# A change to a kernel

A Trainium2 kernel in raw Bass. Each change is traced through the code before it is run; then its result is given, and at the end why.

## The inputs

From the reference program:

~~~python
kernel_name = 'mk_flamingo_gated_d2_seqx_r4_423b48'
~~~

The reference program's inputs, by name, type and shape:

~~~text
x: float32 [8, 256, 512]
ctx_2048: float32 [8, 256, 512]
mask_BxS2_bk0: bool [8, 256]
g_xattn: float32 [2]
g_ffn: float32 [2]
L0_xattn_ssm_kernel: float32 [32, 512]
L0_xattn_D: float32 [32]
L0_ffn_w1: float32 [1408, 512]
L0_ffn_w2: float32 [1408, 512]
L0_ffn_w3: float32 [512, 1408]
L1_ffn_w1: float32 [2048, 512]
L1_ffn_w2: float32 [2048, 512]
L1_ffn_w3: float32 [512, 2048]
~~~

## The kernel

This version passes the check below. Parts that the changes do not touch are left out, as marked.

~~~python
from contextlib import ExitStack
import concourse.bass as bass
from concourse import mybir
ALU = mybir.AluOpType
ACT = mybir.ActivationFunctionType
F32 = mybir.dt.float32
BF16 = mybir.dt.bfloat16
FP16 = mybir.dt.float16
U8 = mybir.dt.uint8
AX = mybir.AxisListType
P = 128
MAGIC = 1.5 * 2.0 ** 23
QMAX = 127.0
# ... lines 14 to 16 left out
USCALE = 256.0
GSIZE = 64
def at(v, off, dims):
    return bass.AP(v.tensor, v.offset + off, [v.ap[0]] + dims)
def flamingo_two_layers(nc, xc, cx, ctxt_in, ctx_in, mask, g_xattn, g_ffn, taps_in, dskip, a_w, b_w, out):
    NT = xc.shape[0]
    L = xc.shape[2]
    B, C = ctx_in.shape[0], ctx_in.shape[1]
    H = taps_in.shape[0]
    E = C // H
    LB = L // P
    HALVES = C // P
    FA = a_w.shape[2] // LB
    FB = b_w.shape[2] // LB
    JA, JB = FA // P, FB // P
# ... lines 32 to 37 stand in the diff
    AW = LB * FA
    AC = AW // 4
    BCH = 1024
    NBC = 3 * LB * FB // BCH
    PERW = NBC // 3
    NCB = FB // 512
    NGX, NGH = L // GSIZE, FB // GSIZE
    SC = 1.0 / float(L) ** 0.5
    CA = [(0, 512), (512, 512), (1024, 384)]
    UPA = [(2, 3), (0, 1), (4, 5)]
    CONV_ORDER = (2, 3, 0, 1)
    assert L == 512 and C == 256 and E == 8 and B == 8 and NT == H // G == B * HALVES and FA == 1408 and FB == 2048
    with ExitStack() as ctx:
        def sb(name, shape, dt=F32):
            return ctx.enter_context(nc.sbuf_tensor(name, shape, dt))
        def sem(name):
            return ctx.enter_context(nc.semaphore(name))
        x_sb = sb("x_sb", [P, NT, L])
        ident = sb("ident", [P, P])
        ones = sb("ones", [P, P])
        magic = sb("magic", [P, 2])
        gates = sb("gates", [P, 4])
        ln_bn = sb("ln_bn", [P, 4, 2, 6])
        ln_ag = sb("ln_ag", [P, 4, NT, 2])
# ... lines 62 to 67 stand in the diff
        tot = sb("tot", [P, 8])
        a_mean = sb("a_mean", [P, 4])
        a_inv = sb("a_inv", [P, 4])
        a_down = sb("a_down", [P, 1])
        b_fac = sb("b_fac", [P, 4])
        d_sb = sb("d_sb", [H, 1])
        valid = sb("valid", [P, B])
        sm = sb("a_scalars", [P, 4, 12])
        asm = sb("attention_scalars", [P, 4, 4])
        fb_sm = sb("b_scalars", [P, 2, 8])
        R_A = 0
        R_C = 8448
        R_F = R_C + 8192
        R_B = R_F + 10240
        R_M = R_B + 12288
        SPACE = R_M + 4608
        arena = sb("phase_space", [P, SPACE])
        def view(off, shape, dt=F32):
            n = 1
            for s in shape:
                n *= s
            words = n if dt == F32 else n // 2
            v = arena[:, off:off + words]
            if dt != F32:
                v = v.bitcast(dt)
            if len(shape) == 1:
                return v
            names = "abcd"[:len(shape)]
            return v.rearrange(f"p ({' '.join(names)}) -> p {' '.join(names)}", **dict(zip(names, shape)))
        a_wT = [view(R_A, [LB, FA], BF16), view(R_A + AW // 2, [LB, FA], BF16), view(R_A + AW, [JA, L], BF16)]
        a_flat = [view(R_A + w * AW // 2, [AW], BF16) for w in range(3)]
        kp_sb = view(R_A, [TAP])[0:H, :]
# ... lines 100 to 107 stand in the diff
        res = [view(R_M + 1536 + k * L, [LB, P]) for k in range(3)]
        rt = [view(R_M + 3072 + k * L, [L]) for k in range(2)]
        fa_h = [view(R_F + k * FA, [FA]) for k in range(2)]
        fa_ti = [view(R_F + 2816 + k * FA // 2, [FA], BF16) for k in range(2)]
        fa_hT = [view(R_F + 4224 + k * FA // 2, [JA, P], BF16) for k in range(2)]
        fa_s = [view(R_F + 5632 + k * 512, [512]) for k in range(2)]
        fa_xh = [view(R_F + 6656 + k * L, [L]) for k in range(2)]
        fa_q = [view(R_F + 7680 + k * L, [L]) for k in range(2)]
# ... lines 116 to 132 left out
        fb_xh = [view(R_F + 5120 + k * L, [L]) for k in range(2)]
        fb_gx = [view(R_F + 6144 + k * 4 * NGX, [4, NGX]) for k in range(2)]
# ... lines 135 to 141 left out
        psum = ctx.enter_context(nc.psum_tensor("psum", [P, 8, 512], F32))
        def bank(i):
            return psum[:, i, :]
        def bank4(i):
            return psum[:, i, :].rearrange("p (k c) -> p k c", k=4)
        kpad = nc.dram_tensor("kpad", [H, TAP], F32, kind="Internal").ap()
        x2d = nc.dram_tensor("x_between", [HALVES, B, P, L], F32, kind="Internal").ap()
# ... lines 149 to 157 left out
        s_xl = [sem(f"x_loaded{i}") for i in range(NT)]
        s_cx = [sem(f"context_loaded{i}") for i in range(2)]
        s_tp = [sem(f"toeplitz_loaded{i}") for i in range(2)]
        s_ln = [sem(f"ln_steps{i}") for i in range(4)]
        s_rs = [sem(f"rstd_done{i}") for i in range(4)]
        s_xh = sem("conv_x_normed")
        s_xt = sem("conv_x_transposed")
        s_qc = sem("conv_x_copied")
        s_kv = sem("pairs_ready")
        s_y = sem("conv_summed")
# ... lines 168 to 173 stand in the diff
        s_r0 = sem("residual0_done")
        s_w = [[sem(f"a_weight_loaded{w}_{j}") for j in range(4)] for w in range(3)]
# ... lines 176 to 187 left out
        f_si = sem("a_silu_done")
        f_h = sem("a_h_done")
# ... lines 190 to 215 left out
        t_red = sem("b_sums_reduced")
        t_tot = sem("b_totals")
# ... lines 218 to 223 stand in the diff
        g_lo = sem("g_x_low")
        g_xT = [sem(f"g_x_transposed{i}") for i in range(2)]
# ... lines 226 to 237 left out
        def ln_sums(dve, stage, n):
            nc.vector.bn_stats(ln_bn[:, stage, n % 2, :], x_sb[:, n, :]).then_inc(s_ln[stage], 1)
            dve.wait_ge(s_ln[stage], 4 * n + 1)
            nc.vector.bn_aggr(ln_ag[:, stage, n, :], ln_bn[:, stage, n % 2, :]).then_inc(s_ln[stage], 1)
            dve.wait_ge(s_ln[stage], 4 * n + 2)
            nc.vector.tensor_scalar(ln_ve[:, stage, n:n + 1], ln_ag[:, stage, n, 1:2], LN_EPS, None, ALU.add
                                    ).then_inc(s_ln[stage], 1)
            nc.vector.tensor_scalar(ln_nm[:, stage, n:n + 1], ln_ag[:, stage, n, 0:1], -1.0, None, ALU.mult
                                    ).then_inc(s_ln[stage], 1)
        def ln_root(pool, stage, n):
            pool.wait_ge(s_ln[stage], 4 * n + 4)
            nc.gpsimd.tensor_tensor(ln_rs[:, stage, n:n + 1], ln_ve[:, stage, n:n + 1], neg_half[:, :], ALU.pow
                                    ).then_inc(s_rs[stage], 1)
        def ln_norm(pool, stage, n, dst, s_done):
            pool.wait_ge(s_rs[stage], n + 1)
            nc.gpsimd.tensor_scalar(dst, x_sb[:, n, :], ln_nm[:, stage, n:n + 1], ln_rs[:, stage, n:n + 1],
                                    ALU.add, ALU.mult).then_inc(s_done, 1)
# ... lines 255 to 263 left out
        with nc.Block() as block:
            @block.sync
            def _(sp):
# ... lines 267 to 272 stand in the diff
                def load_toeplitz(n):
                    if n >= 2:
                        sp.wait_ge(s_y, 2 * n - 2)
                    rows = kpad[n * G:n * G + G, :]
                    sp.dma_start(toep[n % 2], bass.AP(rows.tensor, rows.offset, [[1, P], [TAP, G], [1, L]])
                                 ).then_inc(s_tp[n % 2], 16)
                def load_weight(w, j):
                    if w == 2:
                        sp.wait_ge(s_wr, 4)
                        sp.wait_ge(s_ws, 4)
                    sp.dma_start(chunk_of(w_in[w % 2], j, AC), a_w[w][:, j * AC:(j + 1) * AC]).then_inc(s_w[w][j], 16)
                def turn_x(t):
                    sp.wait_ge(f_qi, t + 1)
                    if t >= 4:
                        sp.wait_ge(f_up, 3 * (t - 4) + 3)
                    sp.dma_start_transpose(fa_qT[t % 4], fa_qi[t % 2]).then_inc(f_xT[t % 4], 16)
# ... lines 289 to 293 left out
                def store_between(t):
                    sp.wait_ge(f_r, t + 1)
                    dst = x2d[t // B]
                    sp.dma_start(bass.AP(dst.tensor, dst.offset + (t % B) * 2 * E * L, [[P * L, B], [L, 2 * E], [1, L]]),
                                 x_sb[:, t, :]).then_inc(f_st[t // B], 16)
                def reload(i):
                    if i % B == 0:
                        sp.wait_ge(f_st[i // B], 16 * B)
                    sp.dma_start(x_sb[:, i, :], x2d[i // B, i % B]).then_inc(s_xl[i], 16)
                def load_b(j):
                    if j < 2:
                        sp.wait_ge(s_rt, NT)
                        sp.wait_ge(s_prod, 2 * NT)
                    else:
                        sp.wait_ge(s_ba, j - 1)
                    sp.dma_start(b_in[j % 2], b_w[j // PERW][:, (j % PERW) * BCH:(j % PERW + 1) * BCH]
                                 ).then_inc(s_b[j % 2], 16)
# ... lines 311 to 342 left out
                for t in range(NT + 1):
# ... lines 344 to 349 left out
                    if t == 2:
                        sp.wait_ge(s_r0, NT)
                        sp.dma_start(mask_u8, mask.rearrange("b c -> (b c)").rearrange("(a n) -> a n", a=1)
# ... lines 353 to 373 stand in the diff
                    sp.wait_ge(g_hi, n + 1)
                    sp.wait_ge(g_lo, n + 1)
                    if n >= 2:
                        sp.wait_ge(g_up, n * NCB - NCB)
                    sp.dma_start_transpose(fb_qT[k].rearrange("p a k c -> p (a k) c"),
                                           fb_qp[k].rearrange("p a l -> p (a l)")).then_inc(g_xT[k], 16)
                def fb_turn_hidden(n, half):
                    k = n % 2
                    sp.wait_ge(h_hi, n * 4 + 2 * half + 2)
                    sp.wait_ge(h_lo, n * 4 + 2 * half + 2)
                    if half == 0:
                        if n >= 2:
                            sp.wait_ge(g_dn, n - 1)
                        else:
                            sp.wait_ge(c_r, NT)
                    for part in range(2):
                        sp.dma_start_transpose(fb_hT[k][:, part, half * JB // 2:(half + 1) * JB // 2, :],
# ... lines 391 to 398 stand in the diff
            @block.gpsimd
            def _(pool):
                def pairs(n):
                    k = n % 2
                    pool.wait_ge(s_cx[k], 16 * (n // 2 + 1))
                    if n >= 2:
# ... lines 405 to 415 stand in the diff
                def a_norm(t):
                    ln_root(pool, 1, t)
# ... lines 418 to 420 left out
                def a_integers_x(t):
# ... lines 422 to 424 left out
                    nc.gpsimd.tensor_scalar(fa_qi[t % 2], fa_q[t % 2], -MAGIC, 1.0, ALU.add, ALU.mult).then_inc(f_qi, 1)
                def a_integers_h(t):
# ... lines 427 to 429 left out
                    nc.gpsimd.tensor_scalar(fa_ti[t % 2], fa_h[t % 2], -MAGIC, 1.0, ALU.add, ALU.mult).then_inc(f_ti, 1)
                def c_norm(i):
                    ln_root(pool, 2, i)
# ... lines 433 to 435 left out
                        pool.wait_ge(f_q, NT)
                    ln_norm(pool, 2, i, at_xh[i % 2], c_xh)
# ... lines 438 to 444 stand in the diff
                nc.gpsimd.memset(ones[:, :], 1.0).then_inc(s_const, 1)
                nc.gpsimd.memset(magic[:, 0:1], MAGIC).then_inc(s_const, 1)
                nc.gpsimd.memset(magic[:, 1:2], -MAGIC).then_inc(s_const, 1)
                pool.wait_ge(s_id, 1)
                nc.gpsimd.affine_select(out=ident[:, :], in_=ident[:, :], compare_op=ALU.not_equal, fill=1.0,
# ... lines 450 to 469 stand in the diff
                    if t == 1:
                        add_result(NT - 2)
                    if t == 2:
                        add_result(NT - 1)
# ... lines 474 to 477 left out
                    if t == 4:
                        pool.wait_ge(c_mk, 16)
                        nc.gpsimd.tensor_scalar(at_neg, mask_u8.rearrange("p (b c) -> p b c", b=B), -1.0, -NEG,
                                                ALU.add, ALU.mult).then_inc(c_neg, 1)
                    if t >= NT - 2 and t < NT:
                        c_norm(t - (NT - 2))
                for i in range(NT):
                    if i + 2 < NT:
# ... lines 486 to 492 stand in the diff
                    pool.wait_ge(g_r, n + 1)
                    pool.dma_start(out_t[(n % B) * HALVES + n // B], x_sb[:, n, :]).then_inc(g_st[n % 2], 16)
# ... lines 495 to 497 left out
            def _(pe):
                def turn_q(n):
                    pe.wait_ge(s_xh, n + 1)
                    if n >= 1:
                        pe.wait_ge(s_qc, n)
                    if n >= 2:
                        pe.wait_ge(s_prod, 2 * n - 3)
                    for lb in range(LB):
                        last = nc.tensor.transpose(bank4(0)[:, lb, :], xh_c[n % 2][:, lb * P:lb * P + P], ident[:, :])
                    last.then_inc(s_xt, 1)
                def turn_result(n, to, freed):
                    pe.wait_ge(s_res, 2 * n + 2)
                    pe.wait_ge(s_prod, freed)
                    for lb in range(LB):
                        last = nc.tensor.transpose(bank4(to)[:, lb, :], res[n % 3][:, lb, :], ident[:, :])
# ... lines 513 to 519 stand in the diff
                def conv(n):
# ... lines 521 to 526 stand in the diff
                    for lo in CONV_ORDER:
                        if lo == 0 and n + 1 < NT:
                            pe.wait_ge(s_qc, n + 2)
                        last = conv_block(n, 0, lo)
                    last.then_inc(s_y, 1)
                    if n >= 1:
                        pe.wait_ge(s_prod, 2 * n)
# ... lines 534 to 540 left out
                    for lo in CONV_ORDER:
# ... lines 542 to 545 left out
                        last = conv_block(n, 1, lo)
                    last.then_inc(s_y, 1)
                def a_chunk(t, c):
# ... lines 549 to 555 left out
                    for part in range(2):
                        for kk in range(LB):
                            last = nc.tensor.matmul(bank(UPA[c][part])[:, 0:w], fa_qT[t % 4][:, kk, :],
# ... lines 559 to 561 left out
                def a_down_product(t):
# ... lines 563 to 567 left out
                    for c in range(JA):
                        last = nc.tensor.matmul(bank(6 + t % 2), fa_hT[t % 2][:, c, :], a_wT[2][:, c, :],
                                                start=(c == 0), stop=(c == JA - 1))
                    last.then_inc(f_dn, 1)
                def c_turn_x(i):
# ... lines 573 to 577 left out
                    for lb in range(LB):
                        last = nc.tensor.transpose(bank4(i % 2)[:, lb, :], at_xh[i % 2][:, lb * P:lb * P + P], ident[:, :])
# ... lines 580 to 600 left out
                def readout(i):
# ... lines 602 to 607 left out
                    for c in range(HALVES):
                        last = nc.tensor.matmul(bank(5 + i % 2), at_pT[i % 2][:, c, :], at_mem[i % B][:, c, :],
                                                start=(c == 0), stop=(c == HALVES - 1))
                    last.then_inc(c_ro, 1)
                def b_chunk(n, c):
# ... lines 613 to 622 left out
                    for w in range(2):
                        for kk in range(2 * LB):
                            last = nc.tensor.matmul(bank(2 * (m % 3) + w), fb_qT[n % 2][:, kk % 2, kk // 2, :],
# ... lines 626 to 628 left out
                def b_down(n):
# ... lines 630 to 636 left out
                    for half in range(2):
                        pe.wait_ge(h_T[k][half], 32 * (n // 2 + 1))
                        for c in range(half * JB // 2, (half + 1) * JB // 2):
                            for part in range(2):
                                last = nc.tensor.matmul(bank(6 + k), fb_hT[k][:, part, c, :], b_wT[2][:, c, :],
# ... lines 642 to 661 left out
                for i in range(NT):
# ... lines 663 to 666 left out
                        c_turn_x(i + 1)
                    if i == 1:
# ... lines 669 to 675 stand in the diff
                pe.wait_ge(s_bs, NBC)
                b_chunk(0, 0)
# ... lines 678 to 690 left out
            def _(act):
                def copy_q(n):
                    act.wait_ge(s_xt, n + 1)
                    if n >= 2:
                        act.wait_ge(s_prod, 2 * n - 2)
                    src = bank(0)
                    dst = q_ext[n % 2].rearrange("p g c -> p (g c)")
                    nc.scalar.activation(at(dst, 0, [[384, G], [EX, LB * B], [1, E]]),
# ... lines 699 to 704 stand in the diff
                        act.wait_ge(s_r0, n - 1)
                    nc.scalar.activation(rt[n % 2], bank(bk), ACT.Copy, scale=gates[:, 0:1]).then_inc(s_re, 1)
# ... lines 707 to 710 left out
                def ternary(w, j):
# ... lines 712 to 717 left out
                    nc.scalar.activation(chunk_of(a_flat[w], j, AC), src, ACT.Sign, bias=magic[:, 1:2]).then_inc(s_ws, 1)
                def a_round_x(t):
# ... lines 720 to 722 left out
                    nc.scalar.activation(fa_q[t % 2], fa_xh[t % 2], ACT.Identity, bias=magic[:, 0:1],
                                         scale=sm[:, t % 4, 2:3]).then_inc(f_q, 1)
                def a_silu(t, c):
# ... lines 726 to 732 left out
                    nc.scalar.activation(fa_s[m % 2][:, 0:w], bank(UPA[c][0])[:, 0:w], ACT.Silu,
                                         scale=sm[:, t % 4, 3:4]).then_inc(f_si, 1)
                def a_round_h(t):
                    act.wait_ge(f_hs, 4 * t + 3)
                    nc.scalar.activation(fa_h[t % 2], fa_h[t % 2], ACT.Identity, bias=magic[:, 0:1],
                                         scale=sm[:, t % 4, 7:8]).then_inc(f_t, 1)
                def sign_b(j):
                    act.wait_ge(s_b[j % 2], 16 * (j // 2 + 1))
                    nc.scalar.activation(chunk_of(b_flat, j, BCH), b_in[j % 2], ACT.Sign).then_inc(s_bs, 1)
                    act.wait_ge(s_bs, j + 1)
                    nc.scalar.activation(b_in[j % 2], b_in[j % 2], ACT.Abs,
                                         accum_out=b_abs[:, j // PERW, j % PERW:j % PERW + 1]).then_inc(s_ba, 1)
# ... lines 745 to 751 left out
                def softmax(i):
# ... lines 753 to 756 left out
                    nc.scalar.activation(at_p[i % 4], at_v[i % 4], ACT.Exp, bias=asm[:, i % 4, 0:1],
                                         accum_out=asm[:, i % 4, 1:2]).then_inc(c_ex, 1)
                def copy_p(i):
                    act.wait_ge(c_pt, i + 1)
                    if i >= 2:
# ... lines 762 to 768 stand in the diff
                    if n >= 2:
                        act.wait_ge(g_xT[n % 2], 16 * (n // 2))
                    nc.scalar.activation(fb_qp[n % 2][:, 0, :], fb_q[n % 2], ACT.Copy).then_inc(g_hi, 1)
                act.dma_start(kp_sb, taps_in).then_inc(s_kin, 16)
                act.dma_start(d_sb[:, :], dskip.rearrange("(h a) -> h a", a=1)).then_inc(s_dk, 16)
                act.dma_start(gates[:, 0:2], g_xattn.rearrange("(a n) -> a n", a=1).to_broadcast([P, 2])
                              ).then_inc(s_gate, 16)
                act.dma_start(gates[:, 2:4], g_ffn.rearrange("(a n) -> a n", a=1).to_broadcast([P, 2])
                              ).then_inc(s_gate, 16)
                act.wait_ge(s_dadd, 1)
# ... lines 779 to 784 stand in the diff
                act.wait_ge(s_kpad, 16)
# ... lines 786 to 791 stand in the diff
                        for j in range(4):
                            if ABS_STEP[w, j] == n:
# ... lines 794 to 798 left out
                for t in range(NT):
# ... lines 800 to 808 left out
                    if t >= 3:
                        sign_b(t - 3)
# ... lines 811 to 813 left out
                for i in range(NT):
                    softmax(i)
                    if i >= 1:
                        copy_p(i - 1)
# ... lines 818 to 834 stand in the diff
                                         ).then_inc(g_si, 1)
                def round_h(n, half):
                    act.wait_ge(h_x, n * 10 + 9 + half)
                    cols = fb_t[n % 2][:, half * FB // 2:(half + 1) * FB // 2]
                    nc.scalar.activation(cols, cols, ACT.Identity, bias=magic[:, 0:1]).then_inc(h_q, 1)
# ... lines 840 to 844 left out
                                         ACT.Copy).then_inc(h_hi, 1)
                copy_p(NT - 1)
# ... lines 847 to 853 stand in the diff
                        round_h(n, half)
                    for g in range(4):
# ... lines 856 to 897 stand in the diff
                                            ALU.mult, ALU.max).then_inc(s_mean, 1)
                def a_stats(t):
                    dve.wait_ge(s_r0, t + 1)
                    ln_sums(dve, 1, t)
                def a_scale_x(t):
# ... lines 903 to 907 left out
                    nc.vector.tensor_scalar(sm[:, k, 1:2], sm[:, k, 0:1], TINY, 1.0 / QMAX, ALU.max, ALU.mult
# ... lines 909 to 911 left out
                    nc.vector.tensor_scalar(sm[:, k, 3:5], a_mean[:, 0:2], sm[:, k, 1:2], None, ALU.mult
                                            ).then_inc(f_xs, 1)
                def a_product(t, c):
                    c0, w = CA[c]
                    m = 3 * t + c
                    dve.wait_ge(f_si, m + 1)
                    if t >= 2 and c == 0:
                        dve.wait_ge(f_ti, t - 1)
                    nc.vector.scalar_tensor_tensor(fa_h[t % 2][:, c0:c0 + w], bank(UPA[c][1])[:, 0:w], sm[:, t % 4, 4:5],
                                                   fa_s[m % 2][:, 0:w], ALU.mult, ALU.mult).then_inc(f_h, 1)
                def a_scale_h(t):
# ... lines 923 to 927 left out
                    nc.vector.tensor_scalar(sm[:, k, 6:7], sm[:, k, 5:6], TINY, 1.0 / QMAX, ALU.max, ALU.mult
# ... lines 929 to 931 left out
                    nc.vector.tensor_tensor(sm[:, k, 8:9], sm[:, k, 6:7], a_down[:, :], ALU.mult).then_inc(f_hs, 1)
                def a_residual(t):
                    dve.wait_ge(f_dn, t + 1)
                    dve.wait_ge(f_hs, 4 * t + 4)
                    nc.vector.scalar_tensor_tensor(x_sb[:, t, :], bank(6 + t % 2), sm[:, t % 4, 8:9], x_sb[:, t, :],
                                                   ALU.mult, ALU.add).then_inc(f_r, 1)
# ... lines 938 to 964 left out
                def group_scales(src, gx, sm_k, s_steps, base):
                    nc.vector.tensor_reduce(gx[:, 0, :], grouped(src), AX.X, ALU.max, apply_absolute_value=True
                                            ).then_inc(s_steps, 1)
                    dve.wait_ge(s_steps, base + 1)
                    nc.vector.tensor_scalar(gx[:, 1, :], gx[:, 0, :], TINY, None, ALU.max).then_inc(s_steps, 1)
                    dve.wait_ge(s_steps, base + 2)
                    nc.vector.reciprocal(gx[:, 2, :], gx[:, 1, :]).then_inc(s_steps, 1)
                    nc.vector.tensor_reduce(sm_k[0], gx[:, 1, :], AX.X, ALU.max).then_inc(s_steps, 1)
                    dve.wait_ge(s_steps, base + 3)
                    nc.vector.tensor_scalar(gx[:, 2, :], gx[:, 2, :], QMAX, None, ALU.mult).then_inc(s_steps, 1)
                    dve.wait_ge(s_steps, base + 4)
                    nc.vector.reciprocal(sm_k[1], sm_k[0]).then_inc(s_steps, 1)
                    dve.wait_ge(s_steps, base + 6)
                    nc.vector.tensor_scalar(gx[:, 3, :], gx[:, 1, :], sm_k[1], USCALE, ALU.mult, ALU.mult
                                            ).then_inc(s_steps, 1)
# ... lines 980 to 986 stand in the diff
                                            ).then_inc(g_x, 1)
# ... lines 988 to 998 stand in the diff
                def fb_low_x(n):
                    dve.wait_ge(g_hi, n + 1)
                    nc.vector.tensor_tensor(fb_qp[n % 2][:, 1, :], fb_q[n % 2], fb_qp[n % 2][:, 0, :], ALU.subtract
                                            ).then_inc(g_lo, 1)
                def fb_product(n, c):
                    m = NCB * n + c
                    dve.wait_ge(g_si, m + 1)
                    nc.vector.scalar_tensor_tensor(fb_h[n % 2][:, c * 512:(c + 1) * 512], bank(2 * (m % 3) + 1),
                                                   fb_sm[:, n % 2, 3:4], fb_s[m % 2], ALU.mult, ALU.mult).then_inc(g_h, 1)
# ... lines 1008 to 1027 left out
                def low_h(n, g):
                    dve.wait_ge(h_hi, n * 4 + g + 1)
                    nc.vector.tensor_tensor(fb_tp[n % 2][:, 1, g * 512:(g + 1) * 512], fb_t[n % 2][:, g * 512:(g + 1) * 512],
                                            fb_tp[n % 2][:, 0, g * 512:(g + 1) * 512], ALU.subtract).then_inc(h_lo, 1)
                def b_residual(n):
                    dve.wait_ge(g_dn, n + 1)
                    dve.wait_ge(h_x, n * 10 + 8)
                    nc.vector.scalar_tensor_tensor(x_sb[:, n, :], bank(6 + n % 2), fb_sm[:, n % 2, 6:7], x_sb[:, n, :],
                                                   ALU.mult, ALU.add).then_inc(g_r, 1)
# ... lines 1037 to 1078 stand in the diff
                        a_scale_x(t + 3)
                    a_product(t, 1)
# ... lines 1081 to 1088 left out
                    if t == 8:
# ... lines 1090 to 1093 left out
                        nc.vector.tensor_scalar(valid[:, :], valid[:, :], gates[:, 1:2], None, ALU.mult).then_inc(c_val, 1)
                a_residual(NT - 2)
                dve.wait_ge(c_val, 2)
                for i in range(NT):
# ... lines 1098 to 1103 left out
                        a_residual(NT - 1)
                    if i + 3 < NT:
# ... lines 1106 to 1128 stand in the diff
                c_residual(NT - 2)
                b_stats(NT - 3)
# ... lines 1131 to 1133 left out
                for n in range(NT):
                    fb_product(n, 0)
# ... lines 1136 to 1146 stand in the diff
                    scale_h(n)
                    for half in range(2):
# ... lines 1149 to 1154 left out
def kernel(**inputs):
# ... lines 1156 to 1159 left out
    B, C, L = x.shape
# ... lines 1161 to 1170 left out
    for layer in ("L0", "L1"):
        w1, w2, w3 = (np.asarray(inputs[f"{layer}_ffn_w{i}"]) for i in (1, 2, 3))
        rows = [w.reshape(-1, L // P, P).transpose(2, 1, 0).reshape(P, -1) for w in (w1, w2)]
# ... lines 1174 to 1185 left out
~~~

## The check

Each version is built for the chip and then run in the instruction-level simulator with its race detector on. The run must end, and the outputs must be finite and agree with the reference within bounds. A version can fail by a data race, a semaphore race, a deadlock, NaN or inf, wrong values, a read of memory that it has not written, or a refusal by the build. The simulator fills memory that was never written with NaN and refuses most reads of bytes that still belong to an earlier tile. The race detector takes semaphore waits and drains, with what follows from them, as order. Queue order serves between TensorE's matmuls and transposes, except in the row-tile case below; on another engine it does not order a compute instruction's write after an earlier compute instruction's read, whatever the distance. It also counts as data races, when nothing orders them, two engines on one PSUM bank and 32-partition quadrant, reads included; two matmuls from different row tiles of one tiling mode into one bank and quadrant; and two Pool instructions in which different Q7 cores both read or both write the same 16 partitions, the cores being counted from each operand's start partition. A wait on an engine's compute instruction covers its earlier compute instructions. Most reads of SBUF or PSUM bytes last written under another tensor's name are refused, padding included.

## Change 1, to the kernel above

~~~diff
--- before.py
+++ after.py
@@ -32,6 +32,7 @@
     G = 2
     NP = 36
     EX = 12
+    SLOTS = 40
     NKV = LB * G * B * NP
     NCX = LB * G * B * EX
     TAP = taps_in.shape[1]
@@ -62,6 +63,7 @@
         ln_ve = sb("ln_ve", [P, 4, NT])
         ln_nm = sb("ln_nm", [P, 4, NT])
         ln_rs = sb("ln_rs", [P, 4, NT])
+        ln_off = sb("ln_off", [P, NT])
         neg_half = sb("neg_half", [P, 1])
         a_abs = sb("a_abs", [P, 3, 4])
         b_abs = sb("b_abs", [P, 3, PERW])
@@ -100,8 +102,8 @@
         kv = [view(R_C + k * NKV, [LB, G, B * NP]) for k in range(2)]
         cx_sb = [view(R_C + 2 * NKV + k * NCX, [NCX]) for k in range(2)]
         ctxT = view(R_C, [B, LB, C])
-        prod = [view(R_F + k * 2048, [2048]) for k in range(2)]
-        toep = [view(R_F + 4096 + k * G * L, [G, L]) for k in range(2)]
+        prod = [[view(R_F + (2 * k + hh) * 32 * SLOTS, [32 * SLOTS]) for hh in range(G)] for k in range(2)]
+        toep = [view(R_C + 2 * NKV + 2 * NCX + k * G * L, [G, L]) for k in range(2)]
         w_in = [view(R_B + k * AW, [AW]) for k in range(2)]
         xh_c = [view(R_B + 2 * AW + k * L, [L]) for k in range(2)]
         q_ext = [view(R_M + k * 768, [G, 384]) for k in range(2)]
@@ -168,6 +170,9 @@
         s_prod = sem("products_ready")
         s_fold = sem("products_folded")
         s_fold2 = sem("products_folded_twice")
+        s_fold3 = sem("products_folded_thrice")
+        s_off = sem("conv_offset_done")
+        s_sq = sem("squares_ready")
         s_res = sem("heads_reduced")
         s_rt = sem("result_transposed")
         s_re = sem("result_copied")
@@ -218,6 +223,7 @@
         t_fac = sem("b_factors")
         g_xn = sem("g_x_normed")
         g_x = sem("g_x_scale_steps")
+        g_us = sem("g_up_scales")
         g_q = sem("g_x_rounded")
         g_u = sem("g_x_dequantised")
         g_hi = sem("g_x_high")
@@ -267,6 +273,7 @@
                 def load_context(n):
                     if n >= 2:
                         sp.wait_ge(s_kv, n - 1)
+                        sp.wait_ge(s_sq, n - 1)
                     sp.dma_start(cx_sb[n % 2], cx[n]).then_inc(s_cx[n % 2], 16)
                 def load_x(n):
                     sp.dma_start(x_sb[:, n, :], xc[n]).then_inc(s_xl[n], 16)
@@ -353,21 +360,24 @@
                                      .to_broadcast([P, B * C])).then_inc(c_mk, 16)
                     if t >= 3:
                         store_between(t - 3)
-                    if t >= 2:
+                    if 2 <= t < NT - 1:
                         load_b(t - 2)
-                    if t == 12:
-                        for i in range(B):
-                            reload(i)
+                    if 12 <= t < NT:
+                        reload(2 * t - 24)
+                        reload(2 * t - 23)
                 load_memory(0)
                 load_memory(1)
                 store_between(NT - 2)
                 store_between(NT - 1)
                 for b in range(2, B):
                     load_memory(b)
-                    if b < B - 2:
-                        reload(B + 2 * b - 4)
-                        reload(B + 2 * b - 3)
-                for j in range(NT - 1, NBC):
+                    reload(B + b - 2)
+                    if b >= 3:
+                        load_b(NT - 6 + b)
+                reload(NT - 2)
+                load_b(NT + 2)
+                reload(NT - 1)
+                for j in range(NT + 3, NBC):
                     load_b(j)
                 def fb_turn_x(n):
                     k = n % 2
@@ -391,8 +401,9 @@
                                                fb_tp[k][:, part, half * FB // 2:(half + 1) * FB // 2]
                                                ).then_inc(h_T[k][half], 16)
                 fb_turn_x(0)
+                fb_turn_x(1)
                 for n in range(NT):
-                    if n < NT - 1:
+                    if 1 <= n < NT - 1:
                         fb_turn_x(n + 1)
                     for half in range(2):
                         fb_turn_hidden(n, half)
@@ -405,11 +416,25 @@
                         pool.wait_ge(s_y, 2 * n - 2)
                     rows = LB * G * B
                     kv_k = kv[k].rearrange("p l g c -> p (l g c)")
-                    nc.gpsimd.tensor_tensor(at(kv_k, 0, [[NP, rows], [E, 4], [1, E]]),
-                                            at(cx_sb[k], 0, [[EX, rows], [0, 4], [1, E]]),
-                                            at(cx_sb[k], 0, [[EX, rows], [1, 4], [1, E]]), ALU.mult)
+                    nc.gpsimd.tensor_tensor(at(kv_k, E, [[NP, rows], [E, 3], [1, E]]),
+                                            at(cx_sb[k], 0, [[EX, rows], [0, 3], [1, E]]),
+                                            at(cx_sb[k], 1, [[EX, rows], [1, 3], [1, E]]), ALU.mult)
                     nc.gpsimd.tensor_tensor(at(kv_k, 32, [[NP, rows], [1, 4]]), at(cx_sb[k], 0, [[EX, rows], [1, 4]]),
                                             at(cx_sb[k], 4, [[EX, rows], [1, 4]]), ALU.mult).then_inc(s_kv, 1)
+                def conv_offset(n):
+                    pool.wait_ge(s_rs[0], n + 1)
+                    nc.gpsimd.tensor_tensor(ln_off[:, n:n + 1], ln_nm[:, 0, n:n + 1], ln_rs[:, 0, n:n + 1], ALU.mult
+                                            ).then_inc(s_off, 1)
+                def finish_heads(n, hh):
+                    pool.wait_ge(s_fold2, 2 * n + hh + 1)
+                    if n >= 3:
+                        pool.wait_ge(s_rt, n - 2)
+                    pr = prod[n % 2][hh]
+                    dst = at(res[n % 3].rearrange("p l c -> p (l c)"), hh * E, [[2 * E, LB * B], [1, E]])
+                    nc.gpsimd.tensor_tensor(dst, at(pr, 0, [[SLOTS, LB * B], [1, E]]), at(pr, E, [[SLOTS, LB * B], [1, E]]),
+                                            ALU.add).then_inc(s_fold3, 1)
+                    pool.wait_ge(s_fold3, 2 * n + hh + 1)
+                    nc.gpsimd.tensor_tensor(dst, dst, at(pr, 32, [[SLOTS, LB * B], [1, E]]), ALU.add).then_inc(s_res, 1)
                 def add_result(n):
                     pool.wait_ge(s_re, n + 1)
                     nc.gpsimd.tensor_tensor(x_sb[:, n, :], x_sb[:, n, :], rt[n % 2], ALU.add).then_inc(s_r0, 1)
@@ -438,7 +463,7 @@
                 def b_norm(n):
                     ln_root(pool, 3, n)
                     if n >= 2:
-                        pool.wait_ge(g_x, 9 * (n - 2) + 8)
+                        pool.wait_ge(g_x, 8 * (n - 2) + 8)
                     ln_norm(pool, 3, n, fb_xh[n % 2], g_xn)
                 nc.gpsimd.memset(neg_half[:, :], -0.5).then_inc(s_const, 1)
                 nc.gpsimd.memset(ident[:, :], 0.0).then_inc(s_id, 1)
@@ -450,20 +475,27 @@
                                         base=0, pattern=[[-1, P]], channel_multiplier=1).then_inc(s_const, 1)
                 pool.wait_ge(s_const, 5)
                 ln_root(pool, 0, 0)
+                conv_offset(0)
                 pairs(0)
-                ln_root(pool, 0, 1)
-                ln_root(pool, 0, 2)
+                for n in (1, 2):
+                    ln_root(pool, 0, n)
+                    conv_offset(n)
                 for n in range(NT):
+                    if n + 1 < NT:
+                        pairs(n + 1)
                     if n >= NT - 2:
                         a_integers_x(n + 2 - NT)
-                    if n + 1 < NT:
-                        pairs(n + 1)
-                    if n >= 2:
-                        add_result(n - 2)
+                    if n >= 1:
+                        finish_heads(n - 1, 1)
                     if n + 3 < NT:
                         ln_root(pool, 0, n + 3)
+                        conv_offset(n + 3)
+                    if n >= 2:
+                        add_result(n - 2)
                     if n >= NT - 4:
                         a_norm(n + 4 - NT)
+                    finish_heads(n, 0)
+                finish_heads(NT - 1, 1)
                 for t in range(NT + 1):
                     if t < NT - 2:
                         a_integers_x(t + 2)
@@ -486,7 +518,8 @@
                         c_norm(i + 2)
                     if i == 6:
                         b_norm(0)
-                b_norm(1)
+                    if i == 8:
+                        b_norm(1)
                 for n in range(NT):
                     if n + 2 < NT:
                         b_norm(n + 2)
@@ -513,7 +546,7 @@
                     last.then_inc(s_rt, 1)
                 def conv_block(n, hh, lo):
                     for li in range(lo + 1):
-                        last = nc.tensor.matmul(bank(4 * hh + lo)[:, 0:B * NP],
+                        last = nc.tensor.matmul(at(bank(4 * hh + lo), 0, [[64, B], [1, NP]]),
                                                 toep[n % 2][:, hh, (lo - li) * P:(lo - li + 1) * P],
                                                 kv[n % 2][:, li, hh, :], start=(li == 0), stop=(li == lo))
                     return last
@@ -521,6 +554,7 @@
                     if n + 1 < NT:
                         turn_q(n + 1)
                     pe.wait_ge(s_kv, n + 1)
+                    pe.wait_ge(s_sq, n + 1)
                     pe.wait_ge(s_tp[n % 2], 16 * (n // 2 + 1))
                     if n >= 1:
                         pe.wait_ge(s_prod, 2 * n - 1)
@@ -669,7 +703,7 @@
                         a_down_product(NT - 1)
                     if i >= 2:
                         readout(i - 2)
-                    if i == NT - 3:
+                    if i == NT - 1:
                         pe.wait_ge(t_red, 1)
                         nc.tensor.matmul(bank(7)[:, 0:3], ones[:, :], tot[:, 4:7], start=True, stop=True).then_inc(t_tot, 1)
                 pe.wait_ge(g_xT[0], 16)
@@ -699,6 +733,19 @@
                                          at(src, 0, [[E, G], [2 * E, LB * B], [1, E]]), ACT.Copy)
                     nc.scalar.activation(at(dst, E, [[384, G], [EX, LB * B], [1, 4]]),
                                          at(src, 0, [[E, G], [2 * E, LB * B], [1, 4]]), ACT.Copy).then_inc(s_qc, 1)
+                def square(n):
+                    act.wait_ge(s_cx[n % 2], 16 * (n // 2 + 1))
+                    if n >= 2:
+                        act.wait_ge(s_y, 2 * n - 2)
+                    kv_k = kv[n % 2].rearrange("p l g c -> p (l g c)")
+                    nc.scalar.activation(at(kv_k, 0, [[NP, LB * G * B], [1, E]]),
+                                         at(cx_sb[n % 2], 0, [[EX, LB * G * B], [1, E]]), ACT.Square).then_inc(s_sq, 1)
+                def norm_q(n):
+                    act.wait_ge(s_off, n + 1)
+                    if n >= 2:
+                        act.wait_ge(s_xt, n - 1)
+                    nc.scalar.activation(xh_c[n % 2], x_sb[:, n, :], ACT.Identity, bias=ln_off[:, n:n + 1],
+                                         scale=ln_rs[:, 0, n:n + 1]).then_inc(s_xh, 1)
                 def copy_result(n, bk):
                     act.wait_ge(s_rt, n + 1)
                     if n >= 2:
@@ -762,7 +809,7 @@
                         act.wait_ge(c_ro, i - 1)
                     nc.scalar.activation(at_pT[i % 2], bank4(4)[:, 0:HALVES, :], ACT.Copy).then_inc(c_pe, 1)
                 def fb_round_x(n):
-                    act.wait_ge(g_x, 9 * n + 8)
+                    act.wait_ge(g_x, 8 * n + 8)
                     nc.scalar.activation(fb_q[n % 2], fb_q[n % 2], ACT.Identity, bias=magic[:, 0:1]).then_inc(g_q, 1)
                 def fb_high_x(n):
                     act.wait_ge(g_u, n + 1)
@@ -779,6 +826,9 @@
                 act.dma_start(kpad[:, :], kp_sb).then_inc(s_kpad, 16)
                 act.wait_ge(s_gate, 32)
                 nc.scalar.activation(gates[:, :], gates[:, :], ACT.Tanh).then_inc(s_tanh, 1)
+                norm_q(0)
+                square(0)
+                norm_q(1)
                 copy_q(0)
                 act.wait_ge(s_tanh, 1)
                 act.wait_ge(s_const, 5)
@@ -786,6 +836,9 @@
                 for n in range(NT):
                     if n + 1 < NT:
                         copy_q(n + 1)
+                        square(n + 1)
+                    if n + 2 < NT:
+                        norm_q(n + 2)
                     if n >= 2:
                         copy_result(n - 2, 5)
                     for w in range(3):
@@ -818,17 +871,17 @@
                     if 2 <= i + 1 < NT:
                         if i + 1 >= 2:
                             c_copy_x(i + 1)
-                    if i == NT - 6:
-                        fb_round_x(0)
-                    if i == NT - 5:
-                        fb_high_x(0)
-                    if NT - 3 + i < NBC:
-                        sign_b(NT - 3 + i)
+                    if i == 10 or i == 13:
+                        fb_round_x((i - 10) // 3)
+                    if i == 11 or i == 14:
+                        fb_high_x((i - 10) // 3)
+                    if i >= 3 and NT - 6 + i < NBC:
+                        sign_b(NT - 6 + i)
                 def fb_silu(n, c):
                     m = NCB * n + c
                     act.wait_ge(g_up, m + 1)
                     if c == 0:
-                        act.wait_ge(g_x, 9 * n + 9)
+                        act.wait_ge(g_us, n + 1)
                     if m >= 2:
                         act.wait_ge(g_h, m - 1)
                     nc.scalar.activation(fb_s[m % 2], bank(2 * (m % 3)), ACT.Silu, scale=fb_sm[:, n % 2, 2:3]
@@ -847,7 +900,7 @@
                 for n in range(NT):
                     for c in range(NCB):
                         fb_silu(n, c)
-                        if c == 2 and n < NT - 1:
+                        if c == 2 and 1 <= n < NT - 1:
                             fb_round_x(n + 1)
                             fb_high_x(n + 1)
                     for half in range(2):
@@ -856,42 +909,31 @@
                         high_h(n, g)
             @block.vector
             def _(dve):
-                def norm_q(n):
-                    dve.wait_ge(s_rs[0], n + 1)
-                    if n >= 2:
-                        dve.wait_ge(s_xt, n - 1)
-                    nc.vector.tensor_scalar(xh_c[n % 2], x_sb[:, n, :], ln_ag[:, 0, n, 0:1], ln_rs[:, 0, n:n + 1],
-                                            ALU.subtract, ALU.mult).then_inc(s_xh, 1)
                 def products(n, hh):
                     dve.wait_ge(s_y, 2 * n + hh + 1)
                     dve.wait_ge(s_qc, n + 1)
-                    if n >= 1:
-                        dve.wait_ge(s_res, 2 * n - 1 + hh)
-                    y = psum[:, 4 * hh:4 * hh + 4, 0:B * NP].rearrange("p l (b c) -> p l b c", c=NP)
+                    if n >= 2:
+                        dve.wait_ge(s_res, 2 * n - 3 + hh)
+                    y = psum[:, 4 * hh:4 * hh + 4, :].rearrange("p l c -> p (l c)")
                     q = q_ext[n % 2][:, hh, :]
+                    pr = prod[n % 2][hh]
                     rows = LB * B
-                    nc.vector.tensor_tensor(at(prod[hh], 0, [[64, rows], [E, 4], [1, E]]), y[:, :, :, 0:32],
+                    nc.vector.tensor_tensor(at(pr, 0, [[SLOTS, rows], [E, 4], [1, E]]), at(y, 0, [[64, rows], [1, 32]]),
                                             at(q, 0, [[EX, rows], [1, 4], [1, E]]), ALU.mult)
-                    nc.vector.tensor_tensor(at(prod[hh], 33, [[64, rows], [9, 3], [1, E]]), y[:, :, :, 8:32],
+                    nc.vector.tensor_tensor(at(y, NP, [[64, rows], [E, 3], [1, E]]), at(y, E, [[64, rows], [E, 3], [1, E]]),
                                             at(q, 0, [[EX, rows], [0, 3], [1, E]]), ALU.mult)
-                    nc.vector.tensor_tensor(at(prod[hh], 60, [[64, rows], [1, 4]]), y[:, :, :, 32:36],
-                                            at(q, 0, [[EX, rows], [1, 4]]), ALU.mult)
-                    nc.vector.tensor_tensor(at(prod[hh], 32, [[64, rows], [9, 4]]), y[:, :, :, 32:36],
-                                            at(q, 4, [[EX, rows], [1, 4]]), ALU.mult).then_inc(s_prod, 1)
-                def reduce_heads(n, hh):
+                    nc.vector.tensor_tensor(at(pr, 32, [[SLOTS, rows], [4, 2], [1, 4]]),
+                                            at(y, 32, [[64, rows], [0, 2], [1, 4]]),
+                                            at(q, 4, [[EX, rows], [4, 2], [1, 4]]), ALU.mult).then_inc(s_fold, 1)
+                    dve.wait_ge(s_fold, 2 * n + hh + 1)
+                    side = at(pr, 1, [[SLOTS, rows], [9, 3], [1, E]])
+                    nc.vector.tensor_tensor(side, side, at(y, NP, [[64, rows], [E, 3], [1, E]]), ALU.add).then_inc(s_prod, 1)
+                def fold_heads(n, hh):
+                    dve.wait_ge(s_prod, 2 * n + hh + 1)
+                    pr = prod[n % 2][hh]
                     rows = LB * B
-                    dve.wait_ge(s_prod, 2 * n + hh + 1)
-                    nc.vector.tensor_tensor(at(prod[hh], 0, [[64, rows], [1, 32]]), at(prod[hh], 0, [[64, rows], [1, 32]]),
-                                            at(prod[hh], 32, [[64, rows], [1, 32]]), ALU.add).then_inc(s_fold, 1)
-                    dve.wait_ge(s_fold, 2 * n + hh + 1)
-                    nc.vector.tensor_tensor(at(prod[hh], 0, [[64, rows], [1, 16]]), at(prod[hh], 0, [[64, rows], [1, 16]]),
-                                            at(prod[hh], 16, [[64, rows], [1, 16]]), ALU.add).then_inc(s_fold2, 1)
-                    dve.wait_ge(s_fold2, 2 * n + hh + 1)
-                    if n >= 3:
-                        dve.wait_ge(s_rt, n - 2)
-                    nc.vector.tensor_tensor(at(res[n % 3].rearrange("p l c -> p (l c)"), hh * E, [[2 * E, rows], [1, E]]),
-                                            at(prod[hh], 0, [[64, rows], [1, E]]), at(prod[hh], E, [[64, rows], [1, E]]),
-                                            ALU.add).then_inc(s_res, 1)
+                    nc.vector.tensor_tensor(at(pr, 0, [[SLOTS, rows], [1, 16]]), at(pr, 0, [[SLOTS, rows], [1, 16]]),
+                                            at(pr, 16, [[SLOTS, rows], [1, 16]]), ALU.add).then_inc(s_fold2, 1)
                 def a_weight_mean(w):
                     dve.wait_ge(s_tot, w + 1)
                     nc.vector.tensor_scalar(a_mean[:, w:w + 1], bank(4)[:, w:w + 1], 1.0 / (FA * L), TINY,
@@ -980,7 +1022,7 @@
                 def fb_scale_x(n):
                     k = n % 2
                     dve.wait_ge(g_xn, n + 1)
-                    group_scales(fb_xh[k], fb_gx[k], (fb_sm[:, k, 0:1], fb_sm[:, k, 1:2]), g_x, 9 * n)
+                    group_scales(fb_xh[k], fb_gx[k], (fb_sm[:, k, 0:1], fb_sm[:, k, 1:2]), g_x, 8 * n)
                     if n >= 2:
                         dve.wait_ge(g_hi, n - 1)
                     nc.vector.tensor_tensor(grouped(fb_q[k]), grouped(fb_xh[k]), spread(fb_gx[k][:, 2, :], NGX), ALU.mult
@@ -988,11 +1030,11 @@
                 def fb_up_scales(n):
                     k = n % 2
                     nc.vector.tensor_scalar(fb_sm[:, k, 2:4], b_fac[:, 0:2], fb_sm[:, k, 0:1], None, ALU.mult
-                                            ).then_inc(g_x, 1)
+                                            ).then_inc(g_us, 1)
                 def fb_deq_x(n):
                     k = n % 2
                     dve.wait_ge(g_q, n + 1)
-                    dve.wait_ge(g_x, 9 * n + 7)
+                    dve.wait_ge(g_x, 8 * n + 7)
                     nc.vector.scalar_tensor_tensor(grouped(fb_q[k]), grouped(fb_q[k]), MAGIC,
                                                    spread(fb_gx[k][:, 3, :], NGX), ALU.subtract, ALU.mult
                                                    ).then_inc(g_u, 1)
@@ -1037,42 +1079,34 @@
                 dve.wait_ge(s_dk, 16)
                 dve.wait_ge(s_kin, 16)
                 nc.vector.tensor_tensor(kp_sb[:, P - 1:P], kp_sb[:, P - 1:P], d_sb[:, :], ALU.add).then_inc(s_dadd, 1)
-                for n in range(2):
+                for n in range(3):
                     dve.wait_ge(s_xl[n], 16)
                     ln_sums(dve, 0, n)
-                norm_q(0)
-                dve.wait_ge(s_xl[2], 16)
-                ln_sums(dve, 0, 2)
-                norm_q(1)
                 for n in range(NT):
                     products(n, 0)
                     if n in TOT_STEP:
                         a_weight_mean(TOT_STEP[n])
-                    if n >= 1:
-                        reduce_heads(n - 1, 1)
-                    if n + 2 < NT:
-                        norm_q(n + 2)
+                    fold_heads(n, 0)
                     if n in TOT_STEP:
                         w = TOT_STEP[n]
                         dve.wait_ge(s_mean, 2 * w + 1)
                         nc.vector.reciprocal(a_inv[:, w:w + 1], a_mean[:, w:w + 1]).then_inc(s_mean, 1)
+                    if n + 3 < NT:
+                        dve.wait_ge(s_xl[n + 3], 16)
+                        ln_sums(dve, 0, n + 3)
                     if n >= NT - 4:
                         a_stats(n + 4 - NT)
                     products(n, 1)
-                    reduce_heads(n, 0)
-                    if n + 3 < NT:
-                        dve.wait_ge(s_xl[n + 3], 16)
-                        ln_sums(dve, 0, n + 3)
                     if n + 1 in TOT_STEP:
                         w = TOT_STEP[n + 1]
                         dve.wait_ge(s_wa, 4 * w + 4)
                         nc.vector.tensor_reduce(tot[:, w:w + 1], a_abs[:, w, :], AX.X, ALU.add).then_inc(s_red, 1)
+                    fold_heads(n, 1)
                     if n >= NT - 3:
                         a_scale_x(n + 3 - NT)
                 dve.wait_ge(s_tanh, 1)
                 nc.vector.tensor_tensor(a_down[:, :], a_mean[:, 2:3], gates[:, 2:3], ALU.mult).then_inc(s_tanh, 1)
                 dve.wait_ge(s_tanh, 2)
-                reduce_heads(NT - 1, 1)
                 for t in range(NT):
                     a_product(t, 0)
                     if t < NT - 3:
@@ -1106,23 +1140,22 @@
                         c_stats(i + 3)
                     if i >= 4:
                         b_stats(i - 4)
-                    if i == NT - 4:
+                    if i == 10 or i == 13:
+                        fb_scale_x((i - 10) // 3)
+                    if i == 11 or i == 14:
+                        fb_deq_x((i - 10) // 3)
+                    if i == 12 or i == 15:
+                        fb_low_x((i - 10) // 3)
+                    if i == NT - 2:
                         dve.wait_ge(s_ba, NBC)
                         nc.vector.tensor_reduce(tot[:, 4:7], b_abs[:, :, :], AX.X, ALU.add).then_inc(t_red, 1)
-                    if i == NT - 3:
-                        dve.wait_ge(t_tot, 1)
-                        nc.vector.tensor_scalar(b_fac[:, 0:3], bank(7)[:, 0:3], 1.0 / (FB * L), 1.0 / (QMAX * USCALE),
-                                                ALU.mult, ALU.mult).then_inc(t_fac, 1)
-                    if i == NT - 2:
-                        dve.wait_ge(t_fac, 1)
-                        nc.vector.tensor_tensor(b_fac[:, 2:3], b_fac[:, 2:3], gates[:, 3:4], ALU.mult).then_inc(t_fac, 1)
-                        fb_up_scales(0)
-                    if i == NT - 6:
-                        fb_scale_x(0)
-                    if i == NT - 5:
-                        fb_deq_x(0)
-                    if i == NT - 4:
-                        fb_low_x(0)
+                dve.wait_ge(t_tot, 1)
+                nc.vector.tensor_scalar(b_fac[:, 0:3], bank(7)[:, 0:3], 1.0 / (FB * L), 1.0 / (QMAX * USCALE),
+                                        ALU.mult, ALU.mult).then_inc(t_fac, 1)
+                dve.wait_ge(t_fac, 1)
+                nc.vector.tensor_tensor(b_fac[:, 2:3], b_fac[:, 2:3], gates[:, 3:4], ALU.mult).then_inc(t_fac, 1)
+                fb_up_scales(0)
+                fb_up_scales(1)
                 c_residual(NT - 3)
                 weight(NT - 1)
                 b_stats(NT - 4)
@@ -1136,11 +1169,11 @@
                     if n >= 2:
                         b_residual(n - 2)
                     fb_product(n, 1)
-                    if n < NT - 1:
+                    if 1 <= n < NT - 1:
                         fb_scale_x(n + 1)
                         fb_up_scales(n + 1)
                     fb_product(n, 2)
-                    if n < NT - 1:
+                    if 1 <= n < NT - 1:
                         fb_deq_x(n + 1)
                         fb_low_x(n + 1)
                     fb_product(n, 3)
~~~

### Trace

1. The diff, in order.
 - Constants and `ln_off` [P,16] are added.
 - `prod` becomes four 1280-word buffers in R_F, and `toep` moves to R_C.
 - Semaphores `s_fold3`, `s_off`, `s_sq`, `g_us` are added.
 - `load_context` also waits `s_sq`.
 - SP reorders `reload` and `load_b`, and issues `fb_turn_x(1)` early.
 - Pool: `pairs` drops the squares; `conv_offset` and `finish_heads` are new; the loop is reordered; `b_norm(1)` moves to i=8.
 - PE: conv output gets stride 64, an `s_sq` wait is added, and the bank 7 total moves to i=15.
 - ACT: `square` and `norm_q` are new, and `sign_b`, `fb_round_x`, `fb_high_x` are rescheduled.
 - DVE: new `products`/`fold_heads`, `g_x` counts 8 per tile, and up-scales come after the loop.

2. Space. NKV = 4·2·8·36 = 2304 and NCX = 768. `toep` starts at R_C+4608+1536 = 6144 and takes 2048 words, so it ends at 8192 = R_F exactly. `prod` covers R_F 0..5120 of 10240. `ln_off` adds 64 bytes per partition. Does stride 64 leave the bank? 8·64 = 512 columns, so row 8·lo+b falls at 64·row of the flattened four banks. It fits.

3. Pair values. `pairs` writes slots 8..31 as cx[i]·cx[i+d], d=1..3 (largest index 7+3=10 < 12), and slots 32..35 for d=4. `square` writes 0..7. The byte sets are disjoint, and conv waits both `s_kv` and `s_sq` at n+1. Overwrite of kv: both writers wait `s_y` 2n-2, which is conv(n-2) finished. Overwrite of cx: `load_context(n)` waits n-1 on both counts, which covers tile n-2. Closed.

4. Product values. Op 1 gives slots 8d+i = y·q[i+d]. Op 2 puts y_d·q[i] at PSUM column 36+8(d-1)+i, that is 36..59, beside the reads 8..31. Op 3 fills 32..35 with y·q[4+i] and 36..39 with y·q[8+i], the wrapped q[i]. The side add goes to slot 1+9(d-1)+i: 1..8, 10..17, 19..26. Modulo 8 that is i+d, the head element wanted. The fold adds 16..31 to 0..15; Pool adds 0..7, 8..15 and 32..39. The sum equals the old one.

5. Operand legality. Ops 1 to 3 and the side add have one PSUM input and one SBUF input; op 2 writes fp32 to PSUM from VectorE, which the Trainium skill's PSUM page allows (4-byte dtype, at most one PSUM tensor input). Operand shapes differ only by grouping. Element counts agree: 32·32, 32·24, 32·8. Pool's operands are all SBUF.

6. Same-engine hazards on DVE. The side add reads op 1's and op 2's results; `dve.wait_ge(s_fold, 2 * n + hh + 1)` is on op 3 and covers both. The fold waits `s_prod`. Op 2 of the next n overwrites side columns read by the side add: `fold_heads` already waited `s_prod` on that add. Pool's second add waits `s_fold3`. Closed.

7. PSUM sharing. products(n,0) now writes bank 0. `turn_q(n+1)` waits `s_prod` 2(n+1)-3 = 2n-1, products(n-1,0) including the side add. copy_q(n+1) reads bank 0: conv lo=0 waits `s_qc` n+2, then raises `s_y`, which DVE awaits. Bank 5: `pe.wait_ge(s_prod, 2 * n)` precedes the hh=1 work. Closed.

8. `prod` reuse. products(n,hh) waits `s_res` 2n-3+hh, and finish(n-2,hh) raises exactly 2(n-2)+hh+1. For n=2: 1 and 2; n=15: 27 and 28. `res[n%3]` waits `s_rt` n-2. q_ext: copy_q waits `s_prod` 2n-2, products(n-2,1). All match.

9. Normalisation on ACT. The value is x·rs + (-mean·rs), as before. `conv_offset` waits `s_rs`. norm_q(m) waits `s_xt` m-1, the turn of tile m-2. The x load reaches ACT through DVE, `s_ln`, Pool and `s_off`.

10. Cycle at the conv loop? ACT n has norm_q(n+2), needing `s_off` n+3, which Pool gives at n-1 (or before the loop). Pool n: pairs(n+1) needs conv(n-1); finish(n-1,1) needs DVE n-1; ln_root(n+3) needs DVE's sums after fold(n,0); finish(n,0) needs that same fold. DVE n needs finish(n-2,1), Pool n-1. At n=14 Pool takes pairs(15) first, then a_integers_x(0), which needs a_scale_x(0), DVE n=13. No loop appears in the printed lines.

11. Phase A overlay. `fa_h[0]` is R_F 0..1408 and prod[0][0] is 0..1280. finish(14,0) on Pool reads the latter, giving `s_res` 29; DVE directly saw only 28 before a_product(0,0). Does anything order that write? `a_product` waits `f_si`, from ACT after its conv loop; results 14 and 15 pass through turn_result, which waits `s_res` 30 and 32, then ACT's copy_result. The placement of those calls (PE lines 642 to 661, ACT 794 to 808) is left out. `fa_ti[0]` (2816..3520) over prod[1][0] is Pool's own write, behind its `s_fold3` wait at 32 in finish(15,1). The `fa_h[0]` write is not decided by print; if the two copies precede the first silu, it is ordered.

12. SP. load_b: t=2..14 gives 0..12, b=3..7 gives 13..17, then 18, then 19..23, all once. reload: t=12..15 gives 0..7, b=2..7 gives 8..13, then 14, 15. Blocking: load_b(15) needs `s_ba` 14, sign_b(13), ACT i=3; memories 0..5 and tiles to 11 are already issued. load_b(16) needs ACT i=4, with memory 6 and tile 12 issued. load_b(18) needs i=6, and only tile 15 is behind it, read by c_stats at DVE i=12. No cycle shows.

13. Phase B start. sign_b: i=3..13 gives 13..23, so `s_ba` reaches 24 before DVE's wait at i=14; PE takes `t_red` at i=15, and DVE waits `t_tot` after its loop. fb_scale_x(1) at i=13 needs b_norm(1), Pool i=8, with b_stats(1) at DVE i=5. Round i=13, deq and high i=14, low i=15 chain forward.

14. `g_x`: seven increments in `group_scales` plus one is 8; waits 8n+8, 8n+7 and 8(n-2)+8 agree. `g_us`: two up front, then one for each n=1..14, total 16, against n+1. fb_xh[1] (5632..6144) lies on `fa_s[0]`, finished before the DVE statistics that b_norm(1) awaits. The places of fb_q[1] and fb_qT[1] are left out.

15. Weighing. Values, counts and queue orders close. The riskiest new access is the side write into PSUM, closed by `turn_q`'s `s_prod` wait and the `s_fold` wait. What remains is a possible race at step 11 or at the unseen phase B slots. The forecast is that the version passes.

Verdict before the run: it passes the check (chance of passing: 76 in 100).

### Result

The version failed with a data race.

~~~text
RaceCondition: Single-core race (core 0)
WRITE(phase_space) without proper synchronization with prior op READ(phase_space) which is Pool instruction #153, but this WRITE is only synchronized with Pool instructions through #151.
Prior Instruction I-897 :  PL TensorTensor wait:S[products_folded_thrice]>=29 out=[dt.float32@phase_space_set+41728:[[43776, 128], [16, 32], [1, 8]]] in=[dt.float32@phase_space_set+41728:[[43776, 128], [16, 32], [1, 8]], dt.float32@phase_space_set+16672:[[43776, 128], [40, 32], [1, 8]]] op=AluOpType.add  update:S[heads_reduced]++1
Current Instruction I-6354 : DVE TensorScalarPtr wait:S[a_silu_done]>=1 out=[dt.float32@phase_space_set+16640:[[43776, 128], [1, 512]]] in=[dt.float32@psum_set+1536:[[4096, 128], [1, 512]], dt.float32@a_scalars_set+4:[[48, 128], [1, 1]], dt.float32@phase_space_set+22272:[[43776, 128], [1, 512]]] op0=AluOpType.mult reverse0=False op1=AluOpType.mult reverse1=False apply_transpose=False is_tensor_scalar_addr=False is_scalar_tensor_tensor=True is_tensor_tensor_scan=False negate_second_output=False  update:S[a_h_done]++1
~~~

## Trying a fix

Step 11 found this fault. Pool instruction #153 is the second add of `finish_heads(14, 0)`, which raises `s_res` to 29 while reading `prod[0][0]`. DVE I-6354, `a_product(0, 0)`, overwrites that buffer as `fa_h[0]`; `f_si` 1 does not cover the add. DVE needs `s_res` 2*NT, which clears all four buffers.

~~~diff
--- before.py
+++ after.py
@@ -1108,4 +1108,5 @@
                 nc.vector.tensor_tensor(a_down[:, :], a_mean[:, 2:3], gates[:, 2:3], ALU.mult).then_inc(s_tanh, 1)
                 dve.wait_ge(s_tanh, 2)
+                dve.wait_ge(s_res, 2 * NT)
                 for t in range(NT):
                     a_product(t, 0)
~~~

The wait reaches `s_res` 32, the last head add, before any phase A product. Pool's `fa_ti` writes and SP's `fa_hT` writes depend on those products, so they follow too. Pool needs DVE folds already issued, plus `f_q`, `s_re` 14 and `s_rt` 13, likely served without `a_product`, so a deadlock is unlikely. No count changes. The larger risk is a hidden overlap of the early phase B tile 1, whose slots are partly left out. Chance of passing: 77 in 100.

The patched version passed the check.

The run confirms the wait on `s_res` 32 as a cure in the check; the patched version was not run on a chip. It adds more order than the fault needs: 29 would cover the reported write, 30 all of `fa_h[0]`, and 31 `fa_h[1]` and `fa_ti[0]`; 32 also covers `prod[1][1]`, which `fa_ti[1]` and `fa_hT` reach. So overlap of tile 0's products with `finish_heads(15, 0)` and `finish_heads(15, 1)` is given up. The forecast's order for `fa_ti` and `fa_hT` rests partly on left-out waits.

## Why change 1 failed

The check's rule decides: a write needs a wait chain after another engine's read. The Trainium skill's overview calls unsynced access by independent engines a real hazard. Before the change DVE read the old `prod[0]` itself, and the `s_fold` wait at 32 in `reduce_heads(NT - 1, 1)` covered those reads. On a chip DVE could overwrite addends before Pool reads them; whether timing would show it is not run.

The trace in hindsight. Step 11 found the exact pair and the right figure of 28, but left it open: "if the two copies precede the first silu, it is ordered". Step 15 then forecast a pass on that condition. Printed code spoke against it. The ACT loop reaches only `copy_result(n - 2, 5)`, tile 13. Pool takes `add_result(NT - 2)` at `t == 1`, which suggests that tile 14's copy belongs inside phase A. The message settles the condition: `f_si` 1 did not carry order from the finish of tile 14, so the two copies do not both precede the first silu. The silu's input comes likely from `a_integers_x(0)`, issued at n=14 before `finish_heads(14, 0)`, so that chain need not cover the finish.

The removed line `reduce_heads(NT - 1, 1)` before `a_product` also deserved a question: what order did it give, and does the Pool version still give it? The patched version restores that order with one wait.

Step 2's "8192 = R_F exactly" is an offset from R_C; R_F is 16640.

To carry over. When a change moves a buffer's last reads to another engine, find the first writer of the next phase that reuses those bytes and require a wait chain reaching the final read, here `s_res` 30 for `fa_h[0]` and up to 32 for the buffers above it, rather than 28.
